# A change to a kernel

A Trainium2 kernel in raw Bass. Each change is traced through the code before it is run; then its result is given, and at the end why.

## The inputs

The reference program's inputs, by name, type and shape:

~~~text
L0_attn_X: float32 [8, 512, 128]
L0_attn_W_q: float32 [256, 128]
L0_attn_W_k: float32 [256, 128]
L0_attn_W_v: float32 [256, 128]
L0_attn_W_o: float32 [128, 256]
L0_attn_lambda_q1: float32 [16, 8]
L0_attn_lambda_k1: float32 [16, 8]
L0_attn_lambda_q2: float32 [16, 8]
L0_attn_lambda_k2: float32 [16, 8]
L0_attn_rms_scale: float32 [16]
L0_ffn_routing_token: float32 [128]
L0_ffn_gamma_light: float32 [128]
L0_ffn_w1_light: float32 [128, 64]
L0_ffn_b1_light: float32 [64]
L0_ffn_w2_light: float32 [64, 128]
L0_ffn_b2_light: float32 [128]
L0_ffn_gamma_heavy: float32 [128]
L0_ffn_w1_heavy: float32 [128, 512]
L0_ffn_b1_heavy: float32 [512]
L0_ffn_w2_heavy: float32 [512, 128]
L0_ffn_b2_heavy: float32 [128]
~~~

## The kernel

This version passes the check below. Parts that the changes do not touch are left out, as marked.

~~~python
from contextlib import ExitStack
import concourse.bass as bass
from concourse import mybir
F32 = mybir.dt.float32
BF16 = mybir.dt.bfloat16
U32 = mybir.dt.uint32
ALU = mybir.AluOpType
ACT = mybir.ActivationFunctionType
AX = mybir.AxisListType
P = 128
B = 8
N = 512
D = 128
H = 16
DH = 8
QB = N // P
TILES = B * QB
D2 = 2 * DH * H
COMBOS = 2 * H
PAIRS = H // 2
SPLITS = 6
Q_PARTS = (0, 1, 2, 0, 1, 0)
K_PARTS = (0, 0, 0, 1, 1, 2)
KR = SPLITS * DH
KM = KR + 3
HV = 2 * DH + 1
LIGHT = 64
HEAVY = 512
HC = HEAVY // P
TOPK = 128
ITERS = 50
K_ROUTE = 8.0
REBASE = 10
CLIP = 60.0
LN_EPS = 1e-5
NEG = -1.0e30
CUT = -87.3365
SCALE = float(DH) ** -0.5
GROUPS = 5
REBASES = -(-(ITERS - 1) // REBASE)
LAMBDA_INIT = 0.8
LN2 = 0.6931471805599453
LOG_K = 2.0794415416798357
REBASES = -(-(ITERS - 1) // REBASE)
LAMBDA_INIT = 0.8
LN2 = 0.6931471805599453
LOG_K = 2.0794415416798357
REBASES = -(-(ITERS - 1) // REBASE)
LAMBDA_INIT = 0.8
LN2 = 0.6931471805599453
LOG_K = 2.0794415416798357
REBASES = -(-(ITERS - 1) // REBASE)
LAMBDA_INIT = 0.8
LN2 = 0.6931471805599453
LOG_K = 2.0794415416798357
REBASES = -(-(ITERS - 1) // REBASE)
LAMBDA_INIT = 0.8
LN2 = 0.6931471805599453
LOG_K = 2.0794415416798357
REBASES = -(-(ITERS - 1) // REBASE)
LAMBDA_INIT = 0.8
LN2 = 0.6931471805599453
LOG_K = 2.0794415416798357
REBASES = -(-(ITERS - 1) // REBASE)
LAMBDA_INIT = 0.8
LN2 = 0.6931471805599453
LOG_K = 2.0794415416798357
REBASES = -(-(ITERS - 1) // REBASE)
LAMBDA_INIT = 0.8
LN2 = 0.6931471805599453
LOG_K = 2.0794415416798357
LOG_SHIFT = 32
class Chain:
    def __init__(self, engine, done, start=0):
        self.engine, self.done, self.start, self.n = engine, done, start, 0
    def __call__(self, instruction):
        self.n += 1
        instruction.then_inc(self.done, 1)
        self.engine.wait_ge(self.done, self.start + self.n)
class Chain:
    def __init__(self, engine, done, start=0):
        self.engine, self.done, self.start, self.n = engine, done, start, 0
    def __call__(self, instruction):
        self.n += 1
        instruction.then_inc(self.done, 1)
        self.engine.wait_ge(self.done, self.start + self.n)
class Chain:
    def __init__(self, engine, done, start=0):
        self.engine, self.done, self.start, self.n = engine, done, start, 0
    def __call__(self, instruction):
        self.n += 1
        instruction.then_inc(self.done, 1)
        self.engine.wait_ge(self.done, self.start + self.n)
class Chain:
    def __init__(self, engine, done, start=0):
        self.engine, self.done, self.start, self.n = engine, done, start, 0
    def __call__(self, instruction):
        self.n += 1
        instruction.then_inc(self.done, 1)
        self.engine.wait_ge(self.done, self.start + self.n)
class Chain:
    def __init__(self, engine, done, start=0):
        self.engine, self.done, self.start, self.n = engine, done, start, 0
    def __call__(self, instruction):
        self.n += 1
        instruction.then_inc(self.done, 1)
        self.engine.wait_ge(self.done, self.start + self.n)
class Chain:
    def __init__(self, engine, done, start=0):
        self.engine, self.done, self.start, self.n = engine, done, start, 0
    def __call__(self, instruction):
        self.n += 1
        instruction.then_inc(self.done, 1)
        self.engine.wait_ge(self.done, self.start + self.n)
class Chain:
    def __init__(self, engine, done, start=0):
        self.engine, self.done, self.start, self.n = engine, done, start, 0
    def __call__(self, instruction):
        self.n += 1
        instruction.then_inc(self.done, 1)
        self.engine.wait_ge(self.done, self.start + self.n)
class Chain:
    def __init__(self, engine, done, start=0):
        self.engine, self.done, self.start, self.n = engine, done, start, 0
    def __call__(self, instruction):
        self.n += 1
        instruction.then_inc(self.done, 1)
        self.engine.wait_ge(self.done, self.start + self.n)
def program(nc, X, Wq, Wk, Wv, Wo, lq1, lk1, lq2, lk2, rms_scale, route, g_l, w1_l, b1_l, w2_l, b2_l,
            g_h, w1_h, b1_h, w2_h, b2_h, out):
    ctx = ExitStack()
    with ctx:
        ctx.enter_context(nc.allow_non_contiguous_dma("small vectors and rearranged scratch"))
        def sb(name, shape, dt=F32):
            return ctx.enter_context(nc.sbuf_tensor(name, shape, dt))
        def sem(name):
            return ctx.enter_context(nc.semaphore(name))
        q_dram = nc.dram_tensor("q_scratch", (B, COMBOS, KM, N), BF16, kind="Internal").ap()
        k_dram = nc.dram_tensor("k_scratch", (B, COMBOS, KR, N), BF16, kind="Internal").ap()
        v_dram = nc.dram_tensor("v_scratch", (B, P, PAIRS, QB * 2 * HV), F32, kind="Internal").ap()
        u_dram = nc.dram_tensor("u_scratch", (TILES, P), F32, kind="Internal").ap()
        ident = sb("ident", [P, P])
        ident_bf = sb("ident_bf", [P, P], BF16)
        causal_bf = sb("causal_bf", [P, P], BF16)
        eps_col = sb("eps_col", [P, 1])
        shift_col = sb("shift_col", [P, 1])
        w_rows = sb("w_rows", [P, 8, P])
        w_qkv = sb("w_qkv", [P, 6, P])
        w_o = sb("w_o", [P, 2, P])
        o_scale = sb("o_scale", [P, 1])
        lam_in = sb("lam_in", [P, 4, H * DH])
        lam_prod = sb("lam_prod", [P, 2, H * DH])
        lam_sum = sb("lam_sum", [P, 2, H])
        coef = sb("coef", [P, H, 2])
# ... lines 155 to 162 left out
        x = sb("x", [P, TILES, D])
        attn = sb("attn", [P, B, QB, H, 2 * DH])
        st = sb("st", [P, TILES, 6])
        mv = sb("mv", [P, TILES, 2])
        ve = sb("ve", [P, TILES])
        lg = sb("lg", [P, TILES])
        rs = sb("rs", [P, TILES])
        tn = sb("tn", [P, TILES])
        psum = ctx.enter_context(nc.psum_tensor("psum", [P, 8, N], F32))
# ... lines 172 to 182 left out
        def dve_chain(dve):
            return Chain(dve, s_dve, dve_steps[0])
        def newton(dve, link, y, v, t):
            link(nc.vector.tensor_tensor(t, y, y, ALU.mult))
            link(nc.vector.tensor_tensor(t, t, v, ALU.mult))
            link(nc.vector.tensor_scalar(t, t, -0.5, 1.5, ALU.mult, ALU.add))
            link(nc.vector.tensor_tensor(y, y, t, ALU.mult))
        def row_stats(dve, link, src):
            for i in range(TILES):
                ins = nc.vector.bn_stats(st[:, i, :], src(i))
            link(ins)
            for i in range(TILES):
                ins = nc.vector.bn_aggr(mv[:, i, :], st[:, i, :])
            link(ins)
            link(nc.vector.tensor_scalar(ve[:, :], mv[:, :, 1], LN_EPS, None, ALU.add))
        W_DMAS = [0]
        with nc.Block() as block:
            @block.sync
            def _(sp):
                for b in range(B):
                    sp.dma_start(x[:, b * QB:(b + 1) * QB, :],
                                 X[b].rearrange("(t p) d -> p t d", p=P)).then_inc(s_x, 16)
                row = lambda v: v.rearrange("(a n) -> a n", a=1)
                col = lambda v: v.rearrange("(d a) -> d a", a=1)
                loads = [(w_rows[:, 2 * w + t, :], W[t * P:(t + 1) * P, :])
                         for w, W in enumerate((Wq, Wk, Wv)) for t in range(2)]
                loads += [(w_rows[:, 6 + t, :], Wo[:, t * P:(t + 1) * P]) for t in range(2)]
                loads += [(o_scale[r * 2 * DH:(r + 1) * 2 * DH, :], col(rms_scale)) for r in range(P // (2 * DH))]
                loads += [(lam_in[:, i, :], L.rearrange("h d -> (h d)").rearrange("(a n) -> a n", a=1)
                           .to_broadcast([P, H * DH])) for i, L in enumerate((lq1, lq2, lk1, lk2))]
                loads += [(route_row[:, :], row(route).to_broadcast([P, D])),
                          (w1[:, 0:LIGHT], w1_l), (w1[:, LIGHT:], w1_h),
                          (gam[:, 0:1], col(g_l)), (gam[:, 1:2], col(g_h)),
                          (b1c[0:LIGHT, 0:1], col(b1_l)), (b1c[:, 1:], b1_h.rearrange("(c p) -> p c", p=P)),
                          (w2h[:, :, :], w2_h.rearrange("(c p) d -> p c d", p=P)), (w2l[:, :], w2_l),
                          (b2[:, 0, :], row(b2_l).to_broadcast([P, D])),
                          (b2[:, 1, :], row(b2_h).to_broadcast([P, D]))]
                for dst, src in loads:
                    sp.dma_start(dst, src).then_inc(s_w, 16)
                W_DMAS[0] = 16 * len(loads)
            @block.gpsimd
            def _(pool):
                nc.gpsimd.memset(ident[:, :], 0.0).then_inc(s_const, 1)
                nc.gpsimd.memset(ident_bf[:, :], 0.0).then_inc(s_const, 1)
                nc.gpsimd.memset(causal_bf[:, :], 0.0).then_inc(s_const, 1)
                nc.gpsimd.memset(eps_col[:, :], LN_EPS).then_inc(s_const, 1)
                nc.gpsimd.memset(shift_col[:, :], 0.5 * LOG_SHIFT * LN2).then_inc(s_const, 1)
                pool.wait_ge(s_const, 5)
                for tile, op, fill in ((ident, ALU.not_equal, 1.0), (ident_bf, ALU.not_equal, 1.0),
                                       (causal_bf, ALU.is_ge, NEG)):
                    nc.gpsimd.affine_select(out=tile[:, :], in_=tile[:, :], compare_op=op, fill=fill, base=0,
                                            pattern=[[-1, P]], channel_multiplier=1).then_inc(s_const, 1)
            @block.tensor
            def _(pe):
                pe.wait_ge(s_const, 8)
                pe.wait_ge(s_w, W_DMAS[0])
                for i in range(8):
                    ins = nc.tensor.transpose(psum[:, i // 4, (i % 4) * P:(i % 4 + 1) * P], w_rows[:, i, :], ident[:, :])
                ins.then_inc(s_wt, 1)
            @block.vector
            def _(dve):
                link = dve_chain(dve)
                dve.wait_ge(s_w, W_DMAS[0])
                link(nc.vector.tensor_tensor(lam_prod[:, :, :], lam_in[:, 0:2, :], lam_in[:, 2:4, :], ALU.mult))
                nc.vector.tensor_reduce(lam_sum[:, :, :], lam_prod[:, :, :].rearrange("p a (h d) -> p a h d", d=DH),
                                        AX.X, ALU.add).then_inc(s_stat, 1)
                link(nc.vector.tensor_scalar(o_scale[:, :], o_scale[:, :], 1.0 - LAMBDA_INIT, None, ALU.mult))
                nc.vector.tensor_scalar(w1g[:, 0:LIGHT], w1[:, 0:LIGHT], gam[:, 0:1], None, ALU.mult)
                nc.vector.tensor_scalar(w1g[:, LIGHT:], w1[:, LIGHT:], gam[:, 1:2], None, ALU.mult)
                dve.wait_ge(s_wt, 1)
                nc.vector.tensor_copy(w_qkv[:, :, :].rearrange("p a n -> p (a n)"),
                                      psum[:, 0:2, :].rearrange("p a n -> p (a n)")[:, 0:6 * P])
                nc.vector.tensor_scalar(w_o[:, :, :], psum[:, 1, 2 * P:4 * P].rearrange("p (a n) -> p a n", a=2),
                                        o_scale[:, 0:1], None, ALU.mult)
                dve.wait_ge(s_x, 16 * B)
                row_stats(dve, link, lambda i: x[:, i, :])
                nc.vector.memset(coef[:, :, 0], 1.0).then_inc(s_stat, 1)
                dve.wait_ge(s_exp0, 2)
                newton(dve, link, rs[:, :], ve[:, :], tn[:, :])
                link(nc.vector.tensor_tensor(coef[:, :, 1], lam_sum[:, 1, :], lam_sum[:, 0, :], ALU.subtract))
                link(nc.vector.tensor_scalar(coef[:, :, 1], coef[:, :, 1], -LAMBDA_INIT, None, ALU.add))
                dve_steps[0] += link.n
            @block.scalar
            def _(act):
                act.wait_ge(s_stat, 1)
                nc.scalar.activation(lam_sum[:, :, :], lam_sum[:, :, :], ACT.Exp).then_inc(s_exp0, 1)
                act.wait_ge(s_stat, 2)
                nc.scalar.activation(lg[:, :], ve[:, :], ACT.Ln).then_inc(s_log, 1)
                act.wait_ge(s_log, 1)
                nc.scalar.activation(rs[:, :], lg[:, :], ACT.Exp, scale=-0.5).then_inc(s_exp0, 1)
        s_xn = sem("s_xn")
        s_xt = sem("s_xt")
        s_xtc = sem("s_xtc")
        s_proj = sem("s_proj")
        s_hi = sem("s_hi")
        s_res = sem("s_res")
        s_mid = sem("s_mid")
        s_res2 = sem("s_res2")
        s_low = sem("s_low")
        s_vp = sem("s_vp")
        s_v = sem("s_v")
        s_ones = sem("s_ones")
        s_zrow = sem("s_zrow")
        s_zout = sem("s_zout")
        s_qk_out = sem("s_qk_out")
        s_v_out = sem("s_v_out")
        QK_OUT = 2 * SPLITS * 2 * 16
        with ExitStack() as local:
            def tmp(name, shape, dt=F32):
                return local.enter_context(nc.sbuf_tensor(name, shape, dt))
            xn = tmp("xn", [P, 2, QB, D])
            xn_t = tmp("xn_t", [P, 2, N])
            parts = tmp("parts", [P, 4, 3, N], BF16)
            res = tmp("res", [P, 4, N])
            v_out = tmp("v_out", [P, PAIRS, QB, 2, HV])
            zrow = tmp("zrow", [COMBOS, (KM - KR) * N], BF16)
            block = local.enter_context(nc.Block())
            @block.gpsimd
            def _(pool):
                nc.gpsimd.memset(v_out[:, :, :, :, :], 1.0).then_inc(s_ones, 1)
                nc.gpsimd.memset(zrow[:, :], 0.0).then_inc(s_zrow, 1)
                with pool.Fori(0, B) as b:
                    for i in range(4):
                        pool.wait_ge(s_res, 4 * b + i + 1)
                        pool.sem_inc(s_pool_go, 1)
                        nc.gpsimd.tensor_copy(parts[:, i, 1, :], res[:, i, :]).then_inc(s_mid, 1)
                        pool.wait_ge(s_mid, 4 * b + i + 1)
                        nc.gpsimd.tensor_tensor(parts[:, i, 2, :], res[:, i, :], parts[:, i, 1, :],
                                                ALU.subtract).then_inc(s_low, 1)
            @block.vector
            def _(dve):
                with dve.Fori(0, B) as b:
                    for t in range(QB):
                        i = b * QB + t
                        nc.vector.tensor_scalar(xn[:, 0, t, :], x[:, i, :], mv[:, i, 0:1], rs[:, bass.ds(i, 1)],
                                                ALU.subtract, ALU.mult).then_inc(s_xn, 1)
                    for i in range(4):
                        dve.wait_ge(s_hi, 4 * b + i + 1)
                        nc.vector.tensor_tensor(res[:, i, :], psum[:, 1 + i, :], parts[:, i, 0, :],
                                                ALU.subtract).then_inc(s_res, 1)
                    for t in range(QB):
                        if t == 0:
                            dve.wait_ge(s_ones, 1)
                        dve.wait_ge(s_vp, QB * b + (t | 1) + 1)
                        nc.vector.tensor_copy(
                            v_out[:, :, t, :, 0:2 * DH],
                            psum[:, 5 + t // 2, (t % 2) * D2:(t % 2 + 1) * D2]
                            .rearrange("p (a h d) -> p a h d", a=PAIRS, h=2)).then_inc(s_v, 1)
                    dve.wait_ge(s_qk_out, QK_OUT * (b + 1))
                    dve.wait_ge(s_v_out, 16 * (b + 1))
            @block.tensor
            def _(pe):
                with pe.Fori(0, B) as b:
                    pe.wait_ge(s_xn, QB * (b + 1))
                    for t in range(QB):
                        ins = nc.tensor.transpose(psum[:, 0, t * P:(t + 1) * P], xn[:, 0, t, :], ident[:, :])
                    ins.then_inc(s_xt, 1)
                    pe.wait_ge(s_xtc, b + 1)
                    for i in range(4):
                        nc.tensor.matmul(psum[:, 1 + i, :], w_qkv[:, i, :], xn_t[:, 0, :],
                                         start=True, stop=True).then_inc(s_proj, 1)
                    for t in range(QB):
                        nc.tensor.matmul(psum[:, 5 + t // 2, (t % 2) * D2:(t % 2 + 1) * D2],
                                         xn_t[:, 0, t * P:(t + 1) * P],
                                         w_qkv[:, 4:6, :].rearrange("p a n -> p (a n)"),
                                         start=True, stop=True).then_inc(s_vp, 1)
                    pe.wait_ge(s_res, 4 * (b + 1))
                    pe.wait_ge(s_v, QB * (b + 1))
            @block.scalar
            def _(act):
                with act.Fori(0, B) as b:
                    act.wait_ge(s_xt, b + 1)
                    nc.scalar.copy(xn_t[:, 0, :], psum[:, 0, :]).then_inc(s_xtc, 1)
                    for i in range(4):
                        act.wait_ge(s_proj, 4 * b + i + 1)
                        nc.scalar.copy(parts[:, i, 0, :], psum[:, 1 + i, :]).then_inc(s_hi, 1)
                    act.wait_ge(s_qk_out, QK_OUT * (b + 1))
            @block.sync
            def _(sp):
                sp.wait_ge(s_zrow, 1)
                for b in range(B):
                    sp.dma_start(q_dram[b, :, KR:KM, :], zrow[:, :].rearrange("c (r n) -> c r n", n=N))\
                      .then_inc(s_zout, 16)
                with sp.Fori(0, B) as b:
                    sp.wait_ge(s_low, 4 * (b + 1))
                    for which, dram, order in ((0, q_dram, Q_PARTS), (1, k_dram, K_PARTS)):
                        for j, part in enumerate(order):
                            for t in range(2):
                                sp.dma_start(dram[b, t * H:(t + 1) * H, j * DH:(j + 1) * DH, :],
                                             parts[:, 2 * which + t, part, :]).then_inc(s_qk_out, 16)
                    sp.wait_ge(s_v, QB * (b + 1))
                    sp.dma_start(v_dram[b], v_out[:, :, :, :, :].rearrange("p a t h v -> p a (t h v)"))\
                      .then_inc(s_v_out, 16)
                sp.wait_ge(s_qk_out, QK_OUT * B)
                sp.wait_ge(s_v_out, 16 * B)
                sp.wait_ge(s_zout, 16 * B)
        s_load = [sem(f"s_load{p}") for p in range(PAIRS)]
        s_vload = [sem(f"s_vload{p}") for p in range(PAIRS)]
        s_mrow = [sem(f"s_mrow{p}") for p in range(PAIRS)]
        s_kones = sem("s_kones")
        s_score = sem("s_score")
        s_prob = sem("s_prob")
        s_masked = sem("s_masked")
        s_pv = sem("s_pv")
        s_pvc = sem("s_pvc")
        s_ot = sem("s_ot")
        s_oh = sem("s_oh")
        s_rec = sem("s_rec")
        s_recl = sem("s_recl")
        s_o = sem("s_o")
        s_max = sem("s_max")
        s_maxr = sem("s_maxr")
        s_msplit = sem("s_msplit")
        s_mchain = sem("s_mchain")
        s_mt = sem("s_mt")
        s_mtc = sem("s_mtc")
        s_zero = sem("s_zero")
        EXP_BANK, RING, PV_BANK, OT_BANK = (0, 2), (4, 5), 6, 7
        MAX_AHEAD = PAIRS - 2
        ROWS_AHEAD = MAX_AHEAD - 1
        GROUP_CELLS = (
            ((0, 0, 0, 0), (1, 0, 1, 0)),
            ((2, 0, 0, 0), (3, 0, 1, 0)),
            ((0, 1, 0, 0), (0, 3, 0, 384), (1, 1, 1, 0), (1, 3, 1, 384)),
            ((2, 1, 0, 0), (2, 3, 0, 384), (3, 1, 1, 0), (3, 3, 1, 384)),
            ((0, 2, 0, 0), (1, 2, 0, 256), (2, 2, 1, 0), (3, 2, 1, 256)))
        MAX_TILES = tuple((3, (c,)) for c in range(4)) + tuple((2, (c,)) for c in range(4)) \
            + ((1, (0, 1)), (1, (2, 3)), (0, (0, 1, 2, 3)))
        MT = len(MAX_TILES)
        SLOT_TILES = (2, 2, 2, 3, 2)
        def pair_at(b, p, shift):
            row, pair = b + (p + shift) // PAIRS, (p + shift) % PAIRS
            if isinstance(row, int) and not 0 <= row < B:
                return None
            return row, pair, PAIRS * row + pair
        def positive(count):
            return not isinstance(count, int) or count > 0
        with ExitStack() as local:
            def tmp(name, shape, dt=F32):
                return local.enter_context(nc.sbuf_tensor(name, shape, dt))
            q_st = tmp("q_st", [P, 2 * PAIRS, N], BF16)
            k_st = tmp("k_st", [P, COMBOS, N], BF16)
            v_aug = tmp("v_aug", [P, PAIRS, QB * 2 * HV])
            probs = tmp("probs", [P, 2, GROUPS, 2, N])
            nmax = tmp("nmax", [P, 2, QB, 4])
            nres = tmp("nres", [P, 2, QB, 4])
            nparts = tmp("nparts", [P, 2, QB, 4, 3], BF16)
            nrow = tmp("nrow", [12, 2, N], BF16)
            o_t = tmp("o_t", [P, N])
            recip = tmp("recip", [P, QB, 4])
            o_half = tmp("o_half", [P, 2, QB, 4, 2 * DH])
            block = local.enter_context(nc.Block())
            def rows(pair, c):
                return 64 * (c % 2), 2 * pair + c // 2
            def over_rows(engine, body):
                body(0)
                with engine.Fori(1, B - 1) as b:
                    body(b)
                body(B - 1)
            @block.sync
            def _(sp):
                def load(at):
                    b, p, _ = at
                    for half in range(2):
                        src = slice(4 * p + half, 4 * p + half + 3, 2)
                        sp.dma_start(q_st[64 * half:64 * half + KM, 2 * p:2 * p + 2, :],
                                     q_dram[b, src].rearrange("s r n -> r s n")).then_inc(s_load[p], 16)
                        sp.dma_start(k_st[64 * half:64 * half + KR, src, :],
                                     k_dram[b, src].rearrange("s r n -> r s n")).then_inc(s_load[p], 16)
                def load_v(at):
                    b, p, _ = at
                    sp.dma_start(v_aug[:, p, :], v_dram[b, :, p, :]).then_inc(s_vload[p], 16)
                def max_rows(at):
                    _, p, n = at
                    sp.wait_ge(s_mtc, n + 1)
                    for c in range(4):
                        r0, s = rows(p, c)
                        sp.dma_start(q_st[r0 + KR:r0 + KM, s, :], nrow[3 * c:3 * c + 3, p % 2, :])\
                          .then_inc(s_mrow[p], 16)
                def body(b):
                    for p in range(PAIRS):
                        n = PAIRS * b + p
                        at = pair_at(b, p, ROWS_AHEAD)
                        if at:
                            max_rows(at)
                        prev = pair_at(b, p, -1)
                        at = pair_at(b, p, PAIRS - 1)
                        if prev and at:
                            sp.wait_ge(s_pv, prev[2] + 1)
                            load_v(at)
                        at = pair_at(b, p, PAIRS)
                        if at:
                            sp.wait_ge(s_score, GROUPS * (n + 1))
                            load(at)
                sp.wait_ge(s_kones, 4)
                for p in range(PAIRS):
                    load((0, p, p))
                    load_v((0, p, p))
                for p in range(ROWS_AHEAD):
                    max_rows((0, p, p))
                over_rows(sp, body)
            @block.gpsimd
            def _(pool):
                nc.gpsimd.memset(q_st[:, :, :].bitcast(U32), 0).then_inc(s_kones, 1)
                nc.gpsimd.memset(k_st[:, :, :].bitcast(U32), 0).then_inc(s_kones, 1)
                pool.wait_ge(s_kones, 2)
                for half in range(2):
                    nc.gpsimd.memset(k_st[64 * half:64 * half + 64, half::2, :], 1.0).then_inc(s_kones, 1)
                def split_max(at):
                    _, p, n = at
                    pool.wait_ge(s_maxr, MT * (n + 1))
                    if positive(n - 1):
                        pool.wait_ge(s_mt, n - 1)
                    pool.sem_inc(s_pool_go, 1)
                    link = Chain(pool, s_mchain, 4 * n)
                    a, r, o = nmax[:, p % 2], nres[:, p % 2], nparts[:, p % 2]
                    link(nc.gpsimd.tensor_copy(o[:, :, :, 0], a))
                    link(nc.gpsimd.tensor_tensor(r, a, o[:, :, :, 0], ALU.subtract))
                    pool.sem_inc(s_pool_go, 1)
                    link(nc.gpsimd.tensor_copy(o[:, :, :, 1], r))
                    link(nc.gpsimd.tensor_tensor(r, r, o[:, :, :, 1], ALU.subtract))
                    pool.sem_inc(s_pool_go, 1)
                    nc.gpsimd.tensor_copy(o[:, :, :, 2], r).then_inc(s_msplit, 1)
                def mask(n, p, g):
                    pool.wait_ge(s_prob, GROUPS * n + g + 1)
                    cells = probs[:, p % 2, g]
                    if g < 2:
                        views = (cells[:, :, 0:P],)
                    elif g < 4:
                        views = (cells[:, :, 0:P], cells[:, :, 3 * P:4 * P])
                    else:
                        views = (cells.rearrange("p a (k n) -> p (a k) n", n=2 * P)[:, :, 0:P],)
                    pool.sem_inc(s_pool_go, 1)
                    for v in views:
                        ins = nc.gpsimd.affine_select(out=v, in_=v, compare_op=ALU.is_ge, fill=0.0, base=0,
                                                      pattern=[[0, v.shape[1]], [1, P]], channel_multiplier=-1)
                    ins.then_inc(s_masked, 1)
                def join(at):
                    b, p, n = at
                    pool.wait_ge(s_oh, n + 1)
                    oh = o_half[:, p % 2].rearrange("p t (h a) d -> p t h a d", a=2)
                    nc.gpsimd.tensor_tensor(attn[:, b, :, 2 * p:2 * p + 2, :], oh[:, :, :, 0, :], oh[:, :, :, 1, :],
                                            ALU.add).then_inc(s_o, 1)
                def body(b):
                    for p in range(PAIRS):
                        n = PAIRS * b + p
                        for g in range(GROUPS):
                            mask(n, p, g)
                            at = pair_at(b, p, -2)
                            if g == 0 and at:
                                join(at)
                            at = pair_at(b, p, MAX_AHEAD - 1)
                            if g == 1 and at and (at[2] if isinstance(at[2], int) else MAX_AHEAD) >= MAX_AHEAD:
                                split_max(at)
                for n in range(MAX_AHEAD):
                    split_max((0, n, n))
                over_rows(pool, body)
                for shift in (-2, -1):
                    join(pair_at(B, 0, shift) or pair_at(B - 1, 0, PAIRS + shift))
            @block.tensor
            def _(pe):
# ... lines 544 to 572 left out
                def scores(b, p, g):
# ... lines 574 to 583 left out
                    ins.then_inc(s_score, 1)
                def values(at, part):
                    b, p, n = at
                    if part == 0:
# ... lines 588 to 603 left out
                def out_transpose(at):
# ... lines 605 to 608 left out
                    m = n + 1 + ROWS_AHEAD
                    pe.wait_ge(s_mtc, min(m + 1, PAIRS * B) if isinstance(m, int) else m + 1)
                    for t in range(QB):
                        ins = nc.tensor.transpose(psum[:, OT_BANK, t * P:(t + 1) * P], o_t[:, t * P:(t + 1) * P],
                                                  ident[:, :])
                    ins.then_inc(s_ot, 1)
                def body(b):
                    for p in range(PAIRS):
                        prev = pair_at(b, p, -1)
                        ahead = pair_at(b, p, MAX_AHEAD)
                        k = 0
                        for g in range(GROUPS):
                            scores(b, p, g)
                            if prev and g in (1, 2, 3):
                                values(prev, g - 1)
                            for _ in range(SLOT_TILES[g]):
                                if ahead:
                                    max_tile(ahead, k)
                                    k += 1
                            if g == 2 and pair_at(b, p, ROWS_AHEAD):
                                max_transpose(pair_at(b, p, ROWS_AHEAD))
                        if prev:
                            out_transpose(prev)
# ... lines 632 to 643 left out
            def _(act):
                def rows_copy(at):
                    _, p, n = at
                    act.wait_ge(s_mt, n + 1)
                    if positive(n - 1):
                        b = at[0]
                        if p >= 2:
                            act.wait_ge(s_mrow[p - 2], 64 * (b + 1))
                        else:
                            act.wait_ge(s_mrow[PAIRS - 2 + p], 64 * b)
                    nc.scalar.copy(nrow[:, p % 2, :], psum[:, OT_BANK, :].bitcast(BF16)[0:12, 0:N]).then_inc(s_mtc, 1)
                def pv_copy(at):
                    _, p, n = at
                    act.wait_ge(s_pv, n + 1)
                    if positive(n):
                        act.wait_ge(s_ot, n)
                    nc.scalar.copy(o_t[:, :], psum[:, PV_BANK, :]).then_inc(s_pvc, 1)
                def body(b):
                    for p in range(PAIRS):
                        n = PAIRS * b + p
                        for g in range(GROUPS):
                            act.wait_ge(s_score, GROUPS * n + g + 1)
                            if g == 0 and positive(n - 1):
                                act.wait_ge(s_pv, n - 1)
                            base = EXP_BANK[(GROUPS * p + g) % 2]
                            nc.scalar.activation(probs[:, p % 2, g], psum[:, base:base + 2, :], ACT.Exp,
                                                 scale=SCALE).then_inc(s_prob, 1)
                            if g == 2 and pair_at(b, p, ROWS_AHEAD):
                                rows_copy(pair_at(b, p, ROWS_AHEAD))
                            if g == 3 and pair_at(b, p, -1):
                                pv_copy(pair_at(b, p, -1))
                for n in range(ROWS_AHEAD):
                    rows_copy((0, n, n))
                over_rows(act, body)
                pv_copy((B - 1, PAIRS - 1, PAIRS * B - 1))
            @block.vector
            def _(dve):
                def max_tile(at, k):
# ... lines 682 to 688 left out
                    nc.vector.tensor_reduce(nmax[:, p % 2, qb, combos[0]:combos[-1] + 1],
                                            bank[:, 0:len(combos) * w].rearrange("p (a n) -> p a n", n=w),
                                            AX.X, ALU.max, negate=True).then_inc(s_maxr, 1)
                def normalise(at):
                    _, p, n = at
                    dve.wait_ge(s_ot, n + 1)
                    ot = psum[:, OT_BANK, :].rearrange("p (t c v) -> p t c v", t=QB, c=4)
                    nc.vector.reciprocal(recip[:, :, :], ot[:, :, :, 2 * DH]).then_inc(s_rec, 1)
                    dve.wait_ge(s_rec, n + 1)
                    cf = coef[:, 2 * p:2 * p + 2, :].rearrange("p h a -> p (h a)")[:, None, :].to_broadcast([P, QB, 4])
# ... lines 699 to 702 left out
                    nc.vector.tensor_tensor(o_half[:, p % 2], ot[:, :, :, 0:2 * DH],
                                            recip[:, :, :, None].to_broadcast([P, QB, 4, 2 * DH]),
                                            ALU.mult).then_inc(s_oh, 1)
                def body(b):
                    for p in range(PAIRS):
                        ahead = pair_at(b, p, MAX_AHEAD)
                        k = 0
                        for g in range(GROUPS):
                            for _ in range(SLOT_TILES[g]):
                                if ahead:
                                    max_tile(ahead, k)
                                    k += 1
                            if g == 0 and pair_at(b, p, -2):
                                normalise(pair_at(b, p, -2))
# ... lines 717 to 734 left out
        HR = B * QB * H
        with ExitStack() as local:
            def tmp(name, shape, dt=F32):
                return local.enter_context(nc.sbuf_tensor(name, shape, dt))
# ... lines 739 to 745 left out
            @block.gpsimd
            def _(pool):
                for b in range(B):
                    if b >= 2:
                        pool.wait_ge(s_ss, b - 1)
                    nc.gpsimd.tensor_tensor(sq[:, b % 2], attn[:, b], attn[:, b], ALU.mult).then_inc(s_sq, 1)
                pool.wait_ge(s_hn, 1)
                for b in range(B):
                    r = hy[:, b * QB * H:(b + 1) * QB * H].rearrange("p (t h) -> p t h", t=QB)
                    nc.gpsimd.tensor_tensor(attn[:, b], attn[:, b],
                                            r[:, :, :, None].to_broadcast([P, QB, H, 2 * DH]),
                                            ALU.mult).then_inc(s_hng, 1)
            @block.scalar
            def _(act):
                act.wait_ge(s_ss, B + 1)
                nc.scalar.activation(hy[:, :], hv[:, :], ACT.Ln).then_inc(s_hl, 1)
                act.wait_ge(s_hl, 1)
                nc.scalar.activation(hy[:, :], hy[:, :], ACT.Exp, scale=-0.5).then_inc(s_hr, 1)
                for b in range(B):
                    act.wait_ge(s_at, b + 1)
                    if b >= 2:
                        act.wait_ge(s_op, b - 1)
                    base = 4 * (b % 2)
                    nc.scalar.copy(a_t[:, b % 2], psum[:, base:base + 2, :]).then_inc(s_atc, 1)
                act.wait_ge(s_ln, 1)
                nc.scalar.activation(lg[:, :], ve[:, :], ACT.Ln).then_inc(s_hl, 1)
                act.wait_ge(s_hl, 2)
                nc.scalar.activation(rs[:, :], lg[:, :], ACT.Exp, scale=-0.5).then_inc(s_hr, 1)
            @block.tensor
            def _(pe):
                for b in range(B):
                    base = 4 * (b % 2)
                    pe.wait_ge(s_hng, b + 1)
                    if b >= 2:
                        pe.wait_ge(s_atc, b - 1)
                    for k in range(2):
                        for t in range(QB):
                            ins = nc.tensor.transpose(psum[:, base + k, t * P:(t + 1) * P],
                                                      attn[:, b, t].rearrange("p h d -> p (h d)")[:, k * P:(k + 1) * P],
                                                      ident[:, :])
                    ins.then_inc(s_at, 1)
                    pe.wait_ge(s_atc, b + 1)
                    if b >= 2:
                        pe.wait_ge(s_opc, b - 1)
                    for t in range(QB):
                        for k in range(2):
                            ins = nc.tensor.matmul(psum[:, base + 2, t * P:(t + 1) * P],
                                                   a_t[:, b % 2, k, t * P:(t + 1) * P], w_o[:, k, :],
                                                   start=(k == 0), stop=(k == 1))
                    ins.then_inc(s_op, 1)
            @block.vector
            def _(dve):
                link = dve_chain(dve)
                for b in range(B):
                    dve.wait_ge(s_sq, b + 1)
                    nc.vector.tensor_reduce(hv[:, b * QB * H:(b + 1) * QB * H],
                                            sq[:, b % 2].rearrange("p t h d -> p (t h) d"),
                                            AX.X, ALU.add).then_inc(s_ss, 1)
                dve.wait_ge(s_ss, B)
                nc.vector.tensor_scalar(hv[:, :], hv[:, :], 1.0 / (2 * DH), LN_EPS, ALU.mult, ALU.add)\
                  .then_inc(s_ss, 1)
                dve.wait_ge(s_hr, 1)
                link(nc.vector.tensor_tensor(ht[:, :], hy[:, :], hy[:, :], ALU.mult))
                link(nc.vector.tensor_tensor(ht[:, :], ht[:, :], hv[:, :], ALU.mult))
                link(nc.vector.tensor_scalar(ht[:, :], ht[:, :], -0.5, 1.5, ALU.mult, ALU.add))
                nc.vector.tensor_tensor(hy[:, :], hy[:, :], ht[:, :], ALU.mult).then_inc(s_hn, 1)
                for b in range(B):
                    dve.wait_ge(s_op, b + 1)
                    nc.vector.tensor_copy(ao[:, b * QB:(b + 1) * QB, :].rearrange("p t d -> p (t d)"),
                                          psum[:, 4 * (b % 2) + 2, :]).then_inc(s_opc, 1)
                dve.wait_ge(s_opc, B)
                row_stats(dve, link, lambda i: ao[:, i, :])
                nc.vector.memset(tn[:, :], 0.0).then_inc(s_ln, 1)
                dve.wait_ge(s_hr, 2)
                newton(dve, link, rs[:, :], ve[:, :], tn[:, :])
                for i in range(TILES):
                    ins = nc.vector.tensor_scalar(ao[:, i, :], ao[:, i, :], mv[:, i, 0:1], rs[:, i:i + 1],
                                                  ALU.subtract, ALU.mult)
                link(ins)
                link(nc.vector.tensor_tensor(x[:, :, :], x[:, :, :], ao[:, :, :], ALU.add))
                dve_steps[0] += link.n
# ... lines 827 to 847 left out
        with ExitStack() as local:
            def tmp(name, shape, dt=F32):
                return local.enter_context(nc.sbuf_tensor(name, shape, dt))
# ... lines 851 to 875 left out
            HID_BANKS = (1, 2, 3, 4)
            @block.scalar
            def _(act):
                act.wait_ge(s_l2, 1)
                nc.scalar.activation(lg[:, :], ve[:, :], ACT.Ln).then_inc(s_f1, 1)
                act.wait_ge(s_f1, 1)
                nc.scalar.activation(rs[:, :], lg[:, :], ACT.Exp, scale=-0.5).then_inc(s_f2, 1)
                act.wait_ge(s_l2, 2)
                nc.scalar.activation(lg[:, :], ss[:, :], ACT.Ln, scale=float(2 ** LOG_SHIFT)).then_inc(s_f1, 1)
# ... lines 885 to 896 left out
                for r in range(REBASES):
# ... lines 898 to 900 left out
                    nc.scalar.activation(ts[:, :], tt[:, :], ACT.Ln).then_inc(s_ra, 1)
                act.wait_ge(s_r, 2 + 2 * REBASES)
                nc.scalar.activation(e[:, :], z[:, :], ACT.Exp).then_inc(s_ra, 1)
                for b in range(B):
# ... lines 905 to 913 left out
                act.wait_ge(s_f1, 3)
                nc.scalar.activation(rs[:, :], lg[:, :], ACT.Exp, scale=-0.5).then_inc(s_f2, 1)
            @block.tensor
            def _(pe):
                pe.wait_ge(s_fy, 1)
                nc.tensor.transpose(psum[0:TILES, 7, 0:P], u_col[:, :], ident[:, :]).then_inc(s_tu, 1)
                for b in range(B):
                    pe.wait_ge(s_xr, b + 1)
# ... lines 922 to 927 left out
                    for c in range(1 + HC):
# ... lines 929 to 933 left out
                        nc.tensor.matmul(psum[0:m, HID_BANKS[n % 4], :], w1g[:, w0:w0 + m], xr_t[:, b % 2, :],
                                         start=True, stop=True).then_inc(s_hid, 1)
                    pe.wait_ge(s_gelu, (1 + HC) * (b + 1))
                    if b >= 1:
# ... lines 938 to 951 left out
            @block.gpsimd
            def _(pool):
                for b in range(B):
                    pool.wait_ge(s_ft, b + 1)
            @block.sync
            def _(sp):
                sp.wait_ge(s_tuc, 1)
                sp.dma_start(u_dram[:, :], u_t[:, :]).then_inc(s_udma, 16)
                sp.wait_ge(s_udma, 16)
                sp.dma_start(u[:, :], u_dram.rearrange("(b t) p -> b (t p)", b=B)).then_inc(s_udma, 16)
                for b in range(B):
                    sp.wait_ge(s_fin, b + 1)
                    sp.dma_start(out[b].rearrange("(t p) d -> p t d", p=P), heavy[:, b * QB:(b + 1) * QB, :])\
                      .then_inc(s_out, 16)
                sp.wait_ge(s_out, 16 * B)
            @block.vector
            def _(dve):
# ... lines 969 to 1017 left out
                nc.vector.tensor_scalar(z[:, :], u[:, :], beta[:, 0:1], 0.0, ALU.subtract, ALU.min).then_inc(s_r, 1)
                dve.wait_ge(s_r, 2 + 2 * REBASES)
                link(nc.vector.tensor_scalar(key[:, 0, :], z[:, :], CUT, None, ALU.max))
                for k in range(TOPK // 8):
# ... lines 1022 to 1024 left out
                link(nc.vector.tensor_scalar(sel[:, :], key[:, (TOPK // 8) % 2, :], 1.5 * CUT, None, ALU.is_lt))
                dve.wait_ge(s_ra, 3 + 2 * REBASES)
                link(nc.vector.tensor_scalar(f[:, :], e[:, :], -1.0, 1.0, ALU.mult, ALU.add))
                link(nc.vector.tensor_tensor(e[:, :], e[:, :], f[:, :], ALU.add))
# ... lines 1029 to 1062 left out
_INS = ['L0_attn_X', 'L0_attn_W_q', 'L0_attn_W_k', 'L0_attn_W_v', 'L0_attn_W_o', 'L0_attn_lambda_q1',
# ... lines 1064 to 1067 left out
def kernel(**inputs):
# ... lines 1069 to 1074 left out
    for name in _INS:
        a = _np.ascontiguousarray(inputs[name])
        arrays[f"in_{name}_dram"] = a
        args.append(nc.dram_tensor(f"in_{name}_dram", a.shape, _mybir.dt.from_np(a.dtype), kind="ExternalInput").ap())
    args.append(nc.dram_tensor("out_0_dram", (B, N, D), F32, kind="ExternalOutput").ap())
# ... lines 1080 to 1083 left out
~~~

## The check

Each version is built for the chip and then run in the instruction-level simulator with its race detector on. The run must end, and the outputs must be finite and agree with the reference within bounds. A version can fail by a data race, a semaphore race, a deadlock, NaN or inf, wrong values, a read of memory that it has not written, or a refusal by the build. The simulator fills memory that was never written with NaN and refuses most reads of bytes that still belong to an earlier tile.

## Change 1, to the kernel above

~~~diff
--- before.py
+++ after.py
@@ -19,8 +19,6 @@
 COMBOS = 2 * H
 PAIRS = H // 2
 SPLITS = 6
-Q_PARTS = (0, 1, 2, 0, 1, 0)
-K_PARTS = (0, 0, 0, 1, 1, 2)
 KR = SPLITS * DH
 KM = KR + 3
 HV = 2 * DH + 1
@@ -37,34 +35,6 @@
 CUT = -87.3365
 SCALE = float(DH) ** -0.5
 GROUPS = 5
-REBASES = -(-(ITERS - 1) // REBASE)
-LAMBDA_INIT = 0.8
-LN2 = 0.6931471805599453
-LOG_K = 2.0794415416798357
-REBASES = -(-(ITERS - 1) // REBASE)
-LAMBDA_INIT = 0.8
-LN2 = 0.6931471805599453
-LOG_K = 2.0794415416798357
-REBASES = -(-(ITERS - 1) // REBASE)
-LAMBDA_INIT = 0.8
-LN2 = 0.6931471805599453
-LOG_K = 2.0794415416798357
-REBASES = -(-(ITERS - 1) // REBASE)
-LAMBDA_INIT = 0.8
-LN2 = 0.6931471805599453
-LOG_K = 2.0794415416798357
-REBASES = -(-(ITERS - 1) // REBASE)
-LAMBDA_INIT = 0.8
-LN2 = 0.6931471805599453
-LOG_K = 2.0794415416798357
-REBASES = -(-(ITERS - 1) // REBASE)
-LAMBDA_INIT = 0.8
-LN2 = 0.6931471805599453
-LOG_K = 2.0794415416798357
-REBASES = -(-(ITERS - 1) // REBASE)
-LAMBDA_INIT = 0.8
-LN2 = 0.6931471805599453
-LOG_K = 2.0794415416798357
 REBASES = -(-(ITERS - 1) // REBASE)
 LAMBDA_INIT = 0.8
 LN2 = 0.6931471805599453
@@ -286,93 +256,144 @@
         s_zout = sem("s_zout")
         s_qk_out = sem("s_qk_out")
         s_v_out = sem("s_v_out")
-        QK_OUT = 2 * SPLITS * 2 * 16
+        Q_RUNS = ((0, 3), (0, 2), (0, 1))
+        K_RUNS = ((0, 3), (1, 2), (2, 1))
+        QK_OUT = 2 * 2 * 3 * 16
+        def slot(i, part):
+            return part if i < 2 else 2 - part
+        def positive(count):
+            return not isinstance(count, int) or count > 0
+        def over_row_pairs(engine, body):
+            for s in range(2):
+                body(s, s, True)
+            with engine.Fori(1, B // 2 - 1) as j:
+                for s in range(2):
+                    body(2 * j + s, s, True)
+            for s in range(2):
+                body(B - 2 + s, s, s == 0)
         with ExitStack() as local:
             def tmp(name, shape, dt=F32):
                 return local.enter_context(nc.sbuf_tensor(name, shape, dt))
             xn = tmp("xn", [P, 2, QB, D])
             xn_t = tmp("xn_t", [P, 2, N])
-            parts = tmp("parts", [P, 4, 3, N], BF16)
+            parts = tmp("parts", [P, 2, 4, 3, N], BF16)
             res = tmp("res", [P, 4, N])
-            v_out = tmp("v_out", [P, PAIRS, QB, 2, HV])
+            v_out = tmp("v_out", [P, 2, PAIRS, QB, 2, HV])
             zrow = tmp("zrow", [COMBOS, (KM - KR) * N], BF16)
             block = local.enter_context(nc.Block())
             @block.gpsimd
             def _(pool):
-                nc.gpsimd.memset(v_out[:, :, :, :, :], 1.0).then_inc(s_ones, 1)
+                nc.gpsimd.memset(v_out[:, :, :, :, :, :], 1.0).then_inc(s_ones, 1)
                 nc.gpsimd.memset(zrow[:, :], 0.0).then_inc(s_zrow, 1)
-                with pool.Fori(0, B) as b:
+                def body(b, s, _):
                     for i in range(4):
-                        pool.wait_ge(s_res, 4 * b + i + 1)
+                        pool.wait_ge(s_mid, 4 * b + i + 1)
                         pool.sem_inc(s_pool_go, 1)
-                        nc.gpsimd.tensor_copy(parts[:, i, 1, :], res[:, i, :]).then_inc(s_mid, 1)
-                        pool.wait_ge(s_mid, 4 * b + i + 1)
-                        nc.gpsimd.tensor_tensor(parts[:, i, 2, :], res[:, i, :], parts[:, i, 1, :],
+                        nc.gpsimd.tensor_tensor(parts[:, s, i, slot(i, 2), :], res[:, i, :], parts[:, s, i, 1, :],
                                                 ALU.subtract).then_inc(s_low, 1)
+                over_row_pairs(pool, body)
             @block.vector
             def _(dve):
-                with dve.Fori(0, B) as b:
+                def normed(b, s):
                     for t in range(QB):
                         i = b * QB + t
-                        nc.vector.tensor_scalar(xn[:, 0, t, :], x[:, i, :], mv[:, i, 0:1], rs[:, bass.ds(i, 1)],
+                        m, r = (mv[:, i, 0:1], rs[:, i:i + 1]) if isinstance(i, int) else \
+                            (mv[:, i, 0:1], rs[:, bass.ds(i, 1)])
+                        nc.vector.tensor_scalar(xn[:, s, t, :], x[:, i, :], m, r,
                                                 ALU.subtract, ALU.mult).then_inc(s_xn, 1)
+                def body(b, s, more):
+                    if more:
+                        if positive(b):
+                            dve.wait_ge(s_xt, b)
+                        normed(b + 1, 1 - s)
                     for i in range(4):
                         dve.wait_ge(s_hi, 4 * b + i + 1)
-                        nc.vector.tensor_tensor(res[:, i, :], psum[:, 1 + i, :], parts[:, i, 0, :],
+                        if positive(b):
+                            dve.wait_ge(s_low, 4 * b + i - 3)
+                        nc.vector.tensor_tensor(res[:, i, :], psum[:, 1 + i, :], parts[:, s, i, slot(i, 0), :],
                                                 ALU.subtract).then_inc(s_res, 1)
                     for t in range(QB):
                         if t == 0:
-                            dve.wait_ge(s_ones, 1)
+                            if isinstance(b, int) and b == 0:
+                                dve.wait_ge(s_ones, 1)
+                            if positive(b - 1):
+                                dve.wait_ge(s_v_out, 16 * (b - 1))
                         dve.wait_ge(s_vp, QB * b + (t | 1) + 1)
                         nc.vector.tensor_copy(
-                            v_out[:, :, t, :, 0:2 * DH],
+                            v_out[:, s, :, t, :, 0:2 * DH],
                             psum[:, 5 + t // 2, (t % 2) * D2:(t % 2 + 1) * D2]
                             .rearrange("p (a h d) -> p a h d", a=PAIRS, h=2)).then_inc(s_v, 1)
-                    dve.wait_ge(s_qk_out, QK_OUT * (b + 1))
-                    dve.wait_ge(s_v_out, 16 * (b + 1))
+                normed(0, 0)
+                over_row_pairs(dve, body)
             @block.tensor
             def _(pe):
-                with pe.Fori(0, B) as b:
+                def transposed(b, s):
                     pe.wait_ge(s_xn, QB * (b + 1))
                     for t in range(QB):
-                        ins = nc.tensor.transpose(psum[:, 0, t * P:(t + 1) * P], xn[:, 0, t, :], ident[:, :])
+                        ins = nc.tensor.transpose(psum[:, 0, t * P:(t + 1) * P], xn[:, s, t, :], ident[:, :])
                     ins.then_inc(s_xt, 1)
+                def body(b, s, more):
                     pe.wait_ge(s_xtc, b + 1)
                     for i in range(4):
-                        nc.tensor.matmul(psum[:, 1 + i, :], w_qkv[:, i, :], xn_t[:, 0, :],
+                        if positive(b):
+                            pe.wait_ge(s_res, 4 * b + i - 3)
+                        nc.tensor.matmul(psum[:, 1 + i, :], w_qkv[:, i, :], xn_t[:, s, :],
                                          start=True, stop=True).then_inc(s_proj, 1)
+                    if more:
+                        transposed(b + 1, 1 - s)
                     for t in range(QB):
+                        if positive(b) and t % 2 == 0:
+                            pe.wait_ge(s_v, QB * b + t - 2)
                         nc.tensor.matmul(psum[:, 5 + t // 2, (t % 2) * D2:(t % 2 + 1) * D2],
-                                         xn_t[:, 0, t * P:(t + 1) * P],
+                                         xn_t[:, s, t * P:(t + 1) * P],
                                          w_qkv[:, 4:6, :].rearrange("p a n -> p (a n)"),
                                          start=True, stop=True).then_inc(s_vp, 1)
-                    pe.wait_ge(s_res, 4 * (b + 1))
-                    pe.wait_ge(s_v, QB * (b + 1))
+                transposed(0, 0)
+                over_row_pairs(pe, body)
             @block.scalar
             def _(act):
-                with act.Fori(0, B) as b:
+                def copied(b, s):
                     act.wait_ge(s_xt, b + 1)
-                    nc.scalar.copy(xn_t[:, 0, :], psum[:, 0, :]).then_inc(s_xtc, 1)
+                    if positive(b - 1):
+                        act.wait_ge(s_vp, QB * (b - 1))
+                    nc.scalar.copy(xn_t[:, s, :], psum[:, 0, :]).then_inc(s_xtc, 1)
+                def middle(b, s, i):
+                    act.wait_ge(s_res, 4 * b + i + 1)
+                    nc.scalar.copy(parts[:, s, i, 1, :], res[:, i, :]).then_inc(s_mid, 1)
+                def body(b, s, more):
+                    if positive(b - 1):
+                        act.wait_ge(s_qk_out, QK_OUT * (b - 1))
                     for i in range(4):
                         act.wait_ge(s_proj, 4 * b + i + 1)
-                        nc.scalar.copy(parts[:, i, 0, :], psum[:, 1 + i, :]).then_inc(s_hi, 1)
-                    act.wait_ge(s_qk_out, QK_OUT * (b + 1))
+                        nc.scalar.copy(parts[:, s, i, slot(i, 0), :], psum[:, 1 + i, :]).then_inc(s_hi, 1)
+                        if i > 0:
+                            middle(b, s, i - 1)
+                    if more:
+                        copied(b + 1, 1 - s)
+                    middle(b, s, 3)
+                copied(0, 0)
+                over_row_pairs(act, body)
             @block.sync
             def _(sp):
                 sp.wait_ge(s_zrow, 1)
                 for b in range(B):
                     sp.dma_start(q_dram[b, :, KR:KM, :], zrow[:, :].rearrange("c (r n) -> c r n", n=N))\
                       .then_inc(s_zout, 16)
-                with sp.Fori(0, B) as b:
-                    sp.wait_ge(s_low, 4 * (b + 1))
-                    for which, dram, order in ((0, q_dram, Q_PARTS), (1, k_dram, K_PARTS)):
-                        for j, part in enumerate(order):
-                            for t in range(2):
-                                sp.dma_start(dram[b, t * H:(t + 1) * H, j * DH:(j + 1) * DH, :],
-                                             parts[:, 2 * which + t, part, :]).then_inc(s_qk_out, 16)
+                def body(b, s, _):
+                    for which, dram, runs in ((0, q_dram, Q_RUNS), (1, k_dram, K_RUNS)):
+                        for t in range(2):
+                            i = 2 * which + t
+                            sp.wait_ge(s_low, 4 * b + i + 1)
+                            j = 0
+                            for first, count in runs:
+                                sp.dma_start(dram[b, t * H:(t + 1) * H, 0:KR, :]
+                                             .rearrange("c (d j) n -> c d j n", j=SPLITS)[:, :, j:j + count, :],
+                                             parts[:, s, i, first:first + count, :]).then_inc(s_qk_out, 16)
+                                j += count
                     sp.wait_ge(s_v, QB * (b + 1))
-                    sp.dma_start(v_dram[b], v_out[:, :, :, :, :].rearrange("p a t h v -> p a (t h v)"))\
+                    sp.dma_start(v_dram[b], v_out[:, s].rearrange("p a t h v -> p a (t h v)"))\
                       .then_inc(s_v_out, 16)
+                over_row_pairs(sp, body)
                 sp.wait_ge(s_qk_out, QK_OUT * B)
                 sp.wait_ge(s_v_out, 16 * B)
                 sp.wait_ge(s_zout, 16 * B)
@@ -415,8 +436,6 @@
             if isinstance(row, int) and not 0 <= row < B:
                 return None
             return row, pair, PAIRS * row + pair
-        def positive(count):
-            return not isinstance(count, int) or count > 0
         with ExitStack() as local:
             def tmp(name, shape, dt=F32):
                 return local.enter_context(nc.sbuf_tensor(name, shape, dt))
~~~

### Trace

**Step 1. Inventory.**
- Constants: `Q_PARTS` and `K_PARTS` are removed, and the duplicate `REBASES` … `LOG_K` lines go, with one set left.
- New in the projection phase: `Q_RUNS`, `K_RUNS`, `QK_OUT = 2 * 2 * 3 * 16`, `slot`, a moved `positive`, and `over_row_pairs`.
- Buffers: `parts` and `v_out` gain a leading 2. `xn` and `xn_t` now use both halves.
- Pool: the middle-part copy is removed, leaving only the subtract, which waits on `s_mid`.
- Vector: `normed(b + 1)` runs ahead. New waits on `s_xt`, `s_low`, `s_v_out`; the end-of-row waits on `s_qk_out` and `s_v_out` are removed.
- Tensor: transposes run one row ahead. Per-bank waits on `s_res` and `s_v` replace the end waits.
- Scalar: `copied`, `middle`, and a wait `QK_OUT * (b - 1)` in place of `QK_OUT * (b + 1)`.
- Sync: 12 DMAs per row with rearranged destination rows.

**Step 2. Names and trips.** `over_row_pairs` gives b = 0, 1, then j = 1, 2 gives b = 2..5, then 6, 7. `Fori(1, B // 2 - 1)` is `Fori(1, 3)`, exclusive as in `Fori(1, B - 1)` followed by `body(B - 1)`. Slots are 0,1,0,1,…; `more` is false only for b = 7, so `normed(8)` is never traced. `positive` now stands in program scope ahead of both phases. No printed line still uses `Q_PARTS`.

**Step 3. Do the split products survive?** For q, slot = part: runs give parts 0,1,2 | 0,1 | 0. For k, `2 - part`: slots 0,1,2 hold parts 2,1,0, and the runs give 2,1,0 | 1,0 | 0. Products by j are 0·2, 1·1, 2·0, 0·1, 1·0, 0·0, the same six as before. Both tensors place row d*6+j, so the contraction rows match. Rows 48 to 50 of q are untouched, since `0:KR` is used.

**Step 4. DMA shapes.** The source `parts[:, s, i, first:first+count, :]` is [128, count, 512]; the destination is [16, 8, count, 512]. Element counts agree, c,d order equals partition order, and the run of count*512 is contiguous on both sides. Twelve DMAs of 16 make 192, which is `QK_OUT`.

**Step 5. xn, xn_t and bank 0.** For b = 3, vector waits `s_xt` ≥ 3 (rows 0..2) before writing row 4 into half 0, last read by row 2. Tensor waits `s_xtc` ≥ 4 at row 3 before overwriting bank 0 with row 4. `copied(4)` waits `s_vp` ≥ 12, rows 0..2, and half 0 was last read by row 2's value matmuls. These close exactly.

**Step 6. Banks 1 to 6 and res.** At b = 3, i = 2, tensor waits `s_res` ≥ 11, which is row 2's third subtract; that subtract followed scalar's read through `s_hi`. For values, t = 0 waits `s_v` ≥ 10, row 2's t = 0 and 1, freeing bank 5; t = 2 waits 12, freeing bank 6. `res` tile i is rewritten after `s_low` ≥ 4b+i-3, the pool's last read of it; scalar's read came before through `s_mid`. The pool reads only after `s_mid`, and that implies `s_res`. No collision or hazard remains here.

**Step 7. Can these waits lock?** Row 0: vector norms rows 0 and 1; tensor transposes row 0; scalar copies; tensor projects, transposes row 1, multiplies values. Scalar issues hi 0, hi 1, middle 0 (needs res 0, given by hi 0), and so on, then `copied(1)`, which needs only `s_xt` ≥ 2, then middle 3. Row 3 is alike: `copied(4)` needs values of row 2, which tensor issued earlier. Row 7 skips ahead work. Sync's body needs only `s_low` and `s_v`. Every wait points backwards.

**Step 8. Initial bytes and space.** The ones memset covers both halves of `v_out`, and `s_ones` is waited at b = 0 before the first copy. Growth is 12288 bytes for `parts` and 4352 for `v_out`; this phase's locals stay near 52 KiB, less than the 80 KiB or so of the attention phase. Operands are legal: the pool reads SBUF only, and scalar's new copy is SBUF to SBUF.

**Step 9. Reuse of `parts` against its DMAs.** Scalar, at row b, has `act.wait_ge(s_qk_out, QK_OUT * (b - 1))` before it writes `parts[:, s]`. At b = 2 this is 192, meant as "row 0's twelve DMAs landed". Can other increments be there? Row 1's DMAs increment the same `s_qk_out`. Sync issues row 1's after `s_low` ≥ 5, 6, 7, 8 and `s_v` ≥ 4 for row 0; it never waits for row 0's DMAs to complete. By the time scalar reaches body(2), it has issued all of row 1's middles, so the pool can finish `s_low` = 8 and sync can have row 1's DMAs in flight.

So up to 24 DMAs may be outstanding while the wait asks for 192 of 384. Sharing one queue does not sort this: the Trainium skill on DMA states that completion is not FIFO per issuing engine and that each DMA's 16 increments come from engines finishing independently. It warns specifically that a shared semaphore for two in-flight DMAs lets the later one's early increments fill the earlier one's count. Row 1 can contribute while a row 0 engine is still short.

The removed wait was safe: `QK_OUT * (b + 1)` was the total of everything issued by then, and nothing later could be issued before it passed.

**Step 10. Does another wait order row 0 before row 1's issue?** The loads of sync's body are `s_low` and `s_v` only. Vector's waits are `s_xt`, `s_hi`, `s_low`, `s_v_out`, `s_vp`. Its first `s_v_out` wait is at b = 2, with value 16. Tensor waits on nothing from DMA. Nothing holds row 1 back.

**Step 11. `v_out` the same way.** At b = 2, `dve.wait_ge(s_v_out, 16 * (b - 1))` asks for 16. Row 1's value DMA can be issued once `s_v` ≥ 8, which vector gave at the end of row 1, before this wait. Two DMAs of 16 then feed one wait for 16. The middle trip b = 5 asks for 64 with rows 3 and 4 possibly in flight; b = 7 asks for 96 with rows 5 and 6. The attention phase instead keeps one `s_load`, `s_vload` and `s_mrow` per pair, so its partial counts do not mix.

**Step 12. Later consumers.** The final sync waits ask for the totals of `s_qk_out`, `s_v_out` and `s_zout`, so the scratch reads after the block are ordered. Attention lines partly left out are unaltered.

**Step 13. Weighing.** Arithmetic, banks, layout and liveness closed. What stays open is the partial count on `s_qk_out` (first at row 2) and on `s_v_out`, each satisfiable by increments of different rows' DMAs. The result would be an overwrite of bytes still being read, but the ambiguous wait is the root and is met first. Values probably come out right on a friendly schedule, so the forecast is a semaphore-race report; the remaining doubt is whether the detector treats one queue's DMAs as completing in order.

Verdict before the run: it fails with a semaphore race (chance of passing: 17 in 100).

### Result

The version failed with a semaphore race.

~~~text
SemaphoreRace: Activation (I-8849) waits for semaphore $124 s_qk_out >= 192, which can be met by SP (I-1008) (incremented it to 16), SP (I-1009) (incremented it to 32), SP (I-1010) (incremented it to 48), SP (I-1012) (incremented it to 64), SP (I-1013) (incremented it to 80), SP (I-1014) (incremented it to 96), SP (I-1016) (incremented it to 112), SP (I-1017) (incremented it to 128), SP (I-1018) (incremented it to 144), SP (I-1020) (incremented it to 160), SP (I-1021) (incremented it to 176), SP (I-1022) (incremented it to 192) and also by SP (I-1021) (incremented it to 176), SP (I-1022) (incremented it to 192), SP (I-1026) (incremented it to 208), SP (I-1027) (incremented it to 224), SP (I-1028) (incremented it to 240), SP (I-1030) (incremented it to 256), SP (I-1031) (incremented it to 272), SP (I-1032) (incremented it to 288), SP (I-1034) (incremented it to 304), SP (I-1035) (incremen
~~~

## Trying a fix

Step 9 found this fault. The Activation wait for `s_qk_out >= 192` counts row 0's SP DMAs, I-1008 to I-1022, but row 1's, from I-1026 (208), can also fill it; the message is cut at I-1035. Step 11's `s_v_out` wait needs the same split by slot.

~~~diff
--- before.py
+++ after.py
@@ -255,6 +255,6 @@
         s_zrow = sem("s_zrow")
         s_zout = sem("s_zout")
-        s_qk_out = sem("s_qk_out")
-        s_v_out = sem("s_v_out")
+        s_qk_out = [sem(f"s_qk_out{s}") for s in range(2)]
+        s_v_out = [sem(f"s_v_out{s}") for s in range(2)]
         Q_RUNS = ((0, 3), (0, 2), (0, 1))
         K_RUNS = ((0, 3), (1, 2), (2, 1))
@@ -318,5 +318,5 @@
                                 dve.wait_ge(s_ones, 1)
                             if positive(b - 1):
-                                dve.wait_ge(s_v_out, 16 * (b - 1))
+                                dve.wait_ge(s_v_out[s], 8 * (b - s))
                         dve.wait_ge(s_vp, QB * b + (t | 1) + 1)
                         nc.vector.tensor_copy(
@@ -363,5 +363,5 @@
                 def body(b, s, more):
                     if positive(b - 1):
-                        act.wait_ge(s_qk_out, QK_OUT * (b - 1))
+                        act.wait_ge(s_qk_out[s], QK_OUT // 2 * (b - s))
                     for i in range(4):
                         act.wait_ge(s_proj, 4 * b + i + 1)
@@ -389,12 +389,13 @@
                                 sp.dma_start(dram[b, t * H:(t + 1) * H, 0:KR, :]
                                              .rearrange("c (d j) n -> c d j n", j=SPLITS)[:, :, j:j + count, :],
-                                             parts[:, s, i, first:first + count, :]).then_inc(s_qk_out, 16)
+                                             parts[:, s, i, first:first + count, :]).then_inc(s_qk_out[s], 16)
                                 j += count
                     sp.wait_ge(s_v, QB * (b + 1))
                     sp.dma_start(v_dram[b], v_out[:, s].rearrange("p a t h v -> p a (t h v)"))\
-                      .then_inc(s_v_out, 16)
+                      .then_inc(s_v_out[s], 16)
                 over_row_pairs(sp, body)
-                sp.wait_ge(s_qk_out, QK_OUT * B)
-                sp.wait_ge(s_v_out, 16 * B)
+                for s in range(2):
+                    sp.wait_ge(s_qk_out[s], QK_OUT * (B // 2))
+                    sp.wait_ge(s_v_out[s], 16 * (B // 2))
                 sp.wait_ge(s_zout, 16 * B)
         s_load = [sem(f"s_load{p}") for p in range(PAIRS)]
~~~

Row b has (b - s) / 2 earlier rows in its slot, so 96 * (b - s) and 8 * (b - s) are exactly those rows' totals. Row b's own DMAs are issued only after these waits, through `s_low` and `s_v`, so nothing else can fill the counts. The final totals are 768 and 64 per slot. Two more semaphores are taken, and a hidden fault in the rearranged DMAs remains possible, but a pass is likely. Chance of passing: 86 in 100.

The patched version passed the check.

The run confirms that the split by slot clears the reported race, and that it hid no second fault from the check; the patched version was not run on a chip. The patch cures the fault and gives up no overlap: each wait asks only for its own slot's earlier rows, and row b - 1's DMAs may still be in flight. No run tested the `s_v_out` hunks alone, so the need for them rests on step 11.

## Why change 1 failed

The deciding rule is on the Trainium skill's DMA page: a wait for part of the increments in flight on a shared semaphore can be met by a later DMA's, so each in-flight slot needs its own semaphore.

The original kernel waited for `QK_OUT * (b + 1)`, everything issued, before the next row could start.

The fault is also real for a chip: row 2 may overwrite bytes of `parts` that row 0's DMAs have not read yet. The page reports stale data from such sharing on trn2.

The trace in hindsight. The forecast before the first run was right, and step 9 decided it. Step 11's second fault, on `s_v_out`, is not in the message; the patched version does not have it. Two steps hold a false statement. The first is step 10, "Vector's waits are `s_xt`, `s_hi`, `s_low`, `s_v_out`, `s_vp`"; there are six, with `s_ones` at b = 0, and its conclusion stands. The second is step 8's "80 KiB or so of the attention phase": the printed buffers of that phase come to 101120 bytes per partition, about 99 KiB, and its conclusion that the projection phase needs less stands. The result settles step 13's doubt for a partial count on a shared semaphore: there the checker does not take the DMAs of one queue as completing in order.

To carry over. When a change lets a second buffer slot's DMAs start before the first slot's have completed, check that no wait for a partial total on a shared semaphore can be met by the later slot's increments.
